# A change to a kernel

A Trainium2 kernel in raw Bass. Each change is traced through the code before it is run; then its result is given, and at the end why.

## The inputs

From the reference program:

~~~python
kernel_name = 'mk_gnn_ffn_d1_gnn_r8_a0ba56'
_drawn_inputs = setup_inputs
def setup_inputs(seed: int=0):
    np.random.seed(seed)
    _w = jnp.asarray
    def _rec_inputs():
        import jax
        import jax.numpy as jnp
        _gk = jax.random.key(seed)
        x = -6.415e-05 + 1 * jax.random.normal(jax.random.fold_in(_gk, 1), (1250, 512), jnp.float32)
        _s = jax.random.randint(jax.random.fold_in(_gk, 2), (10000,), 0, 1250, jnp.int32)
        _d = jax.random.randint(jax.random.fold_in(_gk, 3), (10000,), 0, 1250, jnp.int32)
        _loop = jnp.arange(1250, dtype=jnp.int32)
        src = jnp.concatenate([_s, _d, _loop])
        dst = jnp.concatenate([_d, _s, _loop])
        _o = jnp.argsort(dst, stable=True)
        src = src[_o]
        dst = dst[_o]
        edge_attr_512 = -8.16379e-05 + 0.999858 * jax.random.normal(jax.random.fold_in(_gk, 12), (21250, 512), jnp.float32)
        return (x, src, dst, edge_attr_512)
    x, src, dst, edge_attr_512 = _rec_inputs()
    def _L0_gnn_setup():
        import jax, jax.numpy as jnp
        import numpy as np
        N_NODES = 2500
        N_EDGES = 25000
        N_SEG = 16
        EXTENT = 32
        N_PATHS = 64
        OP_SIZE = N_SEG * EXTENT
        key = jax.random.key(seed)
        k1, k2, k3, k4, k5, k6 = jax.random.split(key, 6)
        x_nodes = jax.random.normal(k1, (N_NODES, OP_SIZE), dtype=jnp.float32)
        x_edges = jax.random.normal(k2, (N_EDGES, OP_SIZE), dtype=jnp.float32)
        path_coeffs = jax.random.normal(k3, (N_PATHS,), dtype=jnp.float32)
        src = jax.random.randint(k4, (N_EDGES,), 0, N_NODES, dtype=jnp.int64)
        dst = jax.random.randint(k5, (N_EDGES,), 0, N_NODES, dtype=jnp.int64)
        path_indices = jax.random.randint(k6, (N_PATHS, 3), 0, N_SEG, dtype=jnp.int64)
        return {'x_nodes': x_nodes, 'x_edges': x_edges, 'path_coeffs': path_coeffs, 'src': src, 'dst': dst, 'path_indices': path_indices}
    _L0_gnn_all = _L0_gnn_setup()
    _L0_gnn_in = {k: v for k, v in _L0_gnn_all.items() if k in ('path_coeffs', 'path_indices')}
    del _L0_gnn_all
    def _L0_ffn_setup():
        import jax, jax.numpy as jnp
        import numpy as np
        FP8_MAX = 448.0
        K, N = (512, 512)
        key = jax.random.key(seed)
        kx, kw = jax.random.split(key)
        x = jax.random.normal(kx, (8, 1024, K), dtype=jnp.float32)
        weight = jax.random.normal(kw, (K, N), dtype=jnp.float32) * 0.02
        return {'x': x, 'weight': weight}
    _L0_ffn_all = _L0_ffn_setup()
    _L0_ffn_in = {k: v for k, v in _L0_ffn_all.items() if k in ('weight',)}
    del _L0_ffn_all
    return {'x': x, 'src': src, 'dst': dst, 'edge_attr_512': edge_attr_512, 'L0_gnn_path_coeffs': _L0_gnn_in['path_coeffs'], 'L0_gnn_path_indices': _L0_gnn_in['path_indices'], 'L0_ffn_weight': _L0_ffn_in['weight']}
def setup_inputs(seed=0):
    import zlib
    import numpy as np
    out = dict(_drawn_inputs(seed))
    spreads = {}
    factors = {}
    for name, (base, spread) in spreads.items():
        noise = np.random.default_rng([zlib.crc32(name.encode()), seed]).standard_normal(out[name].shape)
        drawn = base * np.exp(spread * noise) if base else spread * noise
        out[name] = jnp.asarray(drawn.astype(out[name].dtype))
    for name, factor in factors.items():
        out[name] = (out[name] * factor).astype(out[name].dtype)
    return out
~~~

## The kernel

This version passes the check below. Parts that the changes do not touch are left out, as marked.

~~~python
import concourse.bass as bass
from concourse import mybir
from concourse.alu_op_type import AluOpType as ALU
from contextlib import ExitStack
NODES, EDGES, DIM, PATHS = 1250, 21250, 512, 64
SEGS, EXT = 16, 32
P = 128
QUARTERS, EIGHTH = 4, 8
QCOLS = SEGS * EIGHTH
WIN = 32
WIN_TILES, GROUP_TILES = 3, 12
GROUP_WINS = GROUP_TILES // WIN_TILES
FULL_TILES = EDGES // P
TAIL = EDGES - FULL_TILES * P
GROUPS = -(-(FULL_TILES + 1) // GROUP_TILES)
TILES = GROUPS * GROUP_TILES
WINS = TILES // WIN_TILES
PAIRS = GROUPS // 2
# ... lines 19 to 22 left out
AHEAD = 1
GEN_PASSES = -(-NODES // WIN)
TABLE_ROWS = NODES + WIN
NT = 10
LAST = NODES - (NT - 1) * P
HALF = NT // 2
# ... lines 29 to 38 stand in the diff
            ident_c, cols_c, elem_c, out):
    fp32, bf16, i32 = mybir.dt.float32, mybir.dt.bfloat16, mybir.dt.int32
    ACT = mybir.ActivationFunctionType
    AX = mybir.AxisListType.X
    ctx = ExitStack()
    with ctx:
        def sb(name, shape, dt=fp32):
            return ctx.enter_context(nc.sbuf_tensor(name, shape, dt))
        def pb(name, shape, dt=fp32):
            return ctx.enter_context(nc.psum_tensor(name, shape, dt))
        def sem(name):
            return ctx.enter_context(nc.semaphore(name))
        xn_dram = nc.dram_tensor("xn_dram", [NODES, DIM], fp32, kind="Internal").ap()
        table = nc.dram_tensor("sum_table", [QUARTERS, TABLE_ROWS, QCOLS], fp32, kind="Internal").ap()
        x1 = [sb(f"x1_{b}", [P, GROUP_TILES, DIM]) for b in range(2)]
        x2 = [sb(f"x2_{b}", [P, GROUP_TILES, DIM]) for b in range(2)]
# ... lines 55 to 57 left out
        sums = [sb(f"sums_{s}", [P, GROUP_WINS, CHUNK * EIGHTH]) for s in range(2)]
        sums_T = [sb(f"sums_T_{s}", [P, GROUP_WINS, P]) for s in range(2)]
        rows = [sb(f"rows_{b}", [P, GROUP_WINS, QCOLS]) for b in range(2)]
# ... lines 61 to 65 left out
        base_f = sb("base_f", [P, WINS])
        outside = sb("outside", [P, CHECKS])
# ... lines 68 to 70 left out
        row_near = sb("row_near", [1, WINS], i32)
        row_far_f = sb("row_far_f", [1, WINS])
        row_far = sb("row_far", [1, WINS], i32)
# ... lines 74 to 77 left out
        i3_sb = sb("i3_sb", [P, CHUNKS], i32)
        coef_sb = sb("coef_sb", [P, CHUNKS])
        i3_col = sb("i3_col", [P, CHUNKS])
        combine = sb("combine", [P, CHUNKS, QCOLS])
# ... lines 82 to 88 stand in the diff
        mv = sb("mv", [P, NT, 2])
        var_e = sb("var_e", [P, NT])
        std = sb("std", [P, NT])
        inv = sb("inv", [P, NT])
        quot = sb("quot", [P, NT])
        rstd = sb("rstd", [P, NT])
# ... lines 95 to 101 stand in the diff
        scale = sb("scale", [P, 2])
        scale_inv = sb("scale_inv", [P, 2])
        out_scale = sb("out_scale", [P, 1])
        nodes0 = prod[0][:, :, :, :].rearrange("p t q e -> p (t q e)")[:, 0:NT * DIM]\
            .rearrange("p (t c) -> p t c", c=DIM)
        normed0 = prod[1][:, :, :, :].rearrange("p t q e -> p (t q e)")[:, 0:NT * DIM]\
            .rearrange("p (t c) -> p t c", c=DIM)
        w_sb, w_tmp, w_exp = (sb(name, [P, QUARTERS, DIM])[:, :, :] for name in ("w_sb", "w_tmp", "w_exp"))
        nodes1 = x1[0][:, 0:NT, :]
        y = x2[0][:, 0:NT, :]
        expo = x2[1][:, 0:NT, :]
        yq = prod[0][:, :, :, :].rearrange("p t q e -> p (t q e)")[:, 0:NT * DIM // 2]\
            .bitcast(bf16).rearrange("p (t c) -> p t c", c=DIM)
        yqT = prod[0][:, :, :, :].rearrange("p t q e -> p (t q e)")[:, NT * DIM // 2:NT * DIM]\
            .bitcast(bf16).rearrange("p (t k c) -> p t k c", k=4, c=P)
        res = normed0
        acc = [pb(f"acc_{s}", [P, GROUP_WINS, CHUNK * EIGHTH]) for s in range(2)]
        turn = [pb(f"turn_{s}", [P, GROUP_WINS, P]) for s in range(2)]
# ... lines 120 to 127 stand in the diff
        s_src_in = sem("s_src_in")
        s_paths = sem("s_paths")
        s_weight = sem("s_weight")
        s_init = sem("s_init")
        s_dve = sem("s_dve")
# ... lines 133 to 135 left out
        s_normed_out = sem("s_normed_out")
# ... lines 137 to 144 left out
        s_zero = sem("s_zero")
        s_x1 = [sem(f"s_x1_{b}") for b in range(2)]
        s_x2 = [sem(f"s_x2_{b}") for b in range(2)]
# ... lines 148 to 155 left out
        s_rows = [sem(f"s_rows_{b}") for b in range(2)]
        s_added = [sem(f"s_added_{b}") for b in range(2)]
        s_rows_free = [sem(f"s_rows_free_{b}") for b in range(2)]
        s_far = sem("s_far")
# ... lines 160 to 167 stand in the diff
        s_mx1 = sem("s_mx1")
        s_mxb = sem("s_mxb")
        s_norm = sem("s_norm")
        s_y = sem("s_y")
# ... lines 172 to 175 left out
        s_yq = sem("s_yq")
        s_yT = sem("s_yT")
        s_yTc = sem("s_yTc")
        s_mm = sem("s_mm")
# ... lines 180 to 186 stand in the diff
                near()
# ... lines 188 to 193 stand in the diff
            sp.dma_start(dst_sb[:, :], dst_t).then_inc(s_dst, 16)
            for i, (t0, t1) in enumerate(X_CUTS):
                full = min(t1, NT - 1)
                sp.dma_start(nodes0[:, t0:full, :],
# ... lines 198 to 203 stand in the diff
                             edges[bass.ds(row, MAIN_TILES * P), :].rearrange("(t p) c -> p t c", p=P))\
                    .then_inc(s_x2[b], 16)
                if not tail:
                    sp.dma_start(x2[b][:, MAIN_TILES:GROUP_TILES, :],
                                 edges[bass.ds(row + MAIN_TILES * P, 2 * P), :]
                                 .rearrange("(t p) c -> p t c", p=P)).then_inc(s_x2[b], 16)
                else:
                    sp.dma_start(x2[b][:, MAIN_TILES:GROUP_TILES, :],
                                 edges[EDGES - P:EDGES, :].rearrange("(o p) c -> p o c", o=1)
# ... lines 213 to 219 stand in the diff
                    for b in range(2):
                        sp.wait_ge(s_prod[1], AHEAD + (n * PAIRS + it) * CHUNKS + (2 * b - 2))
                        load(2 * it + b, b)
                with sp.Fori(1, PAIRS - 1) as it:
                    step(it)
                for b in range(2):
                    sp.wait_ge(s_prod[1], AHEAD + (n * PAIRS + PAIRS - 1) * CHUNKS + (2 * b - 2))
                    load(GROUPS - 2 + b, b, tail=(b == 1))
            def far(p):
                edge_pass(p)
                sp.wait_ge(s_rows_free[1], AHEAD + (p + 1) * PAIRS)
                sp.sem_inc(s_waited_sp, 1)
            def near():
                edge_pass(0)
                sp.wait_ge(s_prod[1], AHEAD + (PAIRS - 1) * CHUNKS + CHUNKS // 2)
                sp.wait_ge(s_rows_free[0], AHEAD + PAIRS)
                sp.wait_ge(s_rows_free[1], AHEAD + PAIRS - 1)
            sp.wait_ge(s_flag, 1)
# ... lines 238 to 248 stand in the diff
                sp.dma_start(out[t * P:t * P + n, :], res[0:n, t, :]).then_inc(s_out, 16)
            sp.wait_ge(s_out, 16 * NT)
        @block.gpsimd
        def _(pool):
            def take_wait():
                pool.sem_inc(s_waited_pool, 1)
            def indices(g, b):
                nc.gpsimd.tensor_copy(src_slot[b][:, :], src_sb[:, bass.ds(g * GROUP_TILES, GROUP_TILES)])\
                    .then_inc(s_src, 1)
            def gather(n, it, b):
                pool.wait_ge(s_src, (n * PAIRS + it) * 2 + (b + 1))
                take_wait()
                for t in range(GROUP_TILES):
                    nc.gpsimd.indirect_dma_start(
# ... lines 263 to 285 stand in the diff
                with pool.Fori(1, PAIRS) as it:
                    for b in range(2):
                        k = n * PAIRS + it
                        pool.wait_ge(s_prod[1], AHEAD + k * CHUNKS + (2 * b - 2))
# ... lines 290 to 298 stand in the diff
            nc.gpsimd.memset(row_far_f[:, :], 0.0).then_inc(s_far, 1)
            pool.wait_ge(s_far, 1)
            nc.gpsimd.tensor_copy(row_far[:, :], row_far_f[:, :]).then_inc(s_far, 1)
            pool.wait_ge(s_src_in, 16)
            pool.wait_ge(s_flag, 1)
            pool.wait_ge(s_far, 2)
# ... lines 305 to 314 stand in the diff
                pool.wait_ge(s_far, p * 3 + 4)
                take_wait()
# ... lines 317 to 323 stand in the diff
            def link(ins):
                chain[0] += 1
                ins.then_inc(s_dve, 1)
                dve.wait_ge(s_dve, chain[0])
            def layer_stats(nodes, t0, t1, landed=()):
                tiles = range(t0, t1)
                first = chain[0]
                for t in tiles:
                    if t in landed:
                        dve.wait_ge(*landed[t])
                    chain[0] += 1
                    nc.vector.bn_stats(stats[:, t, :], nodes[:, t, :]).then_inc(s_dve, 1)
                for i, t in enumerate(tiles):
                    dve.wait_ge(s_dve, first + i + 1)
                    chain[0] += 1
                    nc.vector.bn_aggr(mv[:, t, :], stats[:, t, :]).then_inc(s_dve, 1)
                dve.wait_ge(s_dve, chain[0])
                nc.vector.tensor_scalar(var_e[:, t0:t1], mv[:, t0:t1, 1], 1e-5, None, ALU.add).then_inc(s_var, 1)
            def rstd_of(t0, t1, k):
                cs = slice(t0, t1)
                dve.wait_ge(s_std, k)
                link(nc.vector.reciprocal(inv[:, cs], std[:, cs]))
                link(nc.vector.tensor_tensor(quot[:, cs], var_e[:, cs], inv[:, cs], ALU.mult))
                link(nc.vector.tensor_tensor(quot[:, cs], quot[:, cs], std[:, cs], ALU.add))
                link(nc.vector.tensor_scalar(quot[:, cs], quot[:, cs], 0.5, None, ALU.mult))
                link(nc.vector.reciprocal(rstd[:, cs], quot[:, cs]))
# ... lines 350 to 354 left out
            def weight_to_fp8():
# ... lines 356 to 361 left out
                nc.vector.tensor_tensor(wq[:, :, :], w_tmp, w_exp, ALU.subtract).then_inc(s_wmax, 1)
            for s in range(2):
                dve.sem_inc(s_prod[s], AHEAD)
            nc.vector.memset(nodes0[96:P, NT - 1, :], 0.0).then_inc(s_zrow, 1)
            link(nc.vector.memset(ones[:, :], 1.0))
# ... lines 367 to 369 left out
            link(nc.vector.tensor_tensor(rel_near[:, :].rearrange("p (w t) -> p w t", t=WIN_TILES),
                                         dst_f[:, :].rearrange("p (w t) -> p w t", t=WIN_TILES),
                                         small[:, 0:WINS].rearrange("p (w o) -> p w o", o=1)
                                         .broadcast_to((P, WINS, WIN_TILES)), ALU.subtract))
            nc.vector.tensor_copy(row_near[:, :], small[0:1, 0:WINS])
            link(nc.vector.tensor_copy(base_f[:, :], small[:, 0:WINS]))
# ... lines 376 to 387 stand in the diff
            landed = {t0: (s_nodes[i], 16 if i < len(X_CUTS) - 1 else 32) for i, (t0, _) in enumerate(X_CUTS)}
            for h in range(2):
                layer_stats(nodes0, h * HALF, (h + 1) * HALF, landed)
                rstd_of(h * HALF, (h + 1) * HALF, h + 1)
                for t in range(h * HALF, (h + 1) * HALF):
                    last = nc.vector.tensor_scalar(normed0[:, t, :], nodes0[:, t, :], mv[:, t, 0:1],
                                                   rstd[:, t:t + 1], ALU.subtract, ALU.mult)
                last.then_inc(s_normed, 1)
            dve.wait_ge(s_const, 16 * 3)
            link(nc.vector.tensor_copy(rel_far[:, :], dst_f[:, :]))
            for rel in (rel_near, rel_far):
                nc.vector.memset(rel[:, FULL_TILES + 1:TILES], -1e5)
                link(nc.vector.tensor_tensor(rel[:, FULL_TILES:FULL_TILES + 1], rel[:, FULL_TILES:FULL_TILES + 1],
                                             elem[:, 1:2], ALU.add))
            dve.wait_ge(s_paths, 16 * 3)
            nc.vector.tensor_scalar(off_a[:, :], paths_sb[:, :, 0], float(EXT), None, ALU.mult)
            link(nc.vector.tensor_scalar(packed_f[:, :], paths_sb[:, :, 1], float(EXT * 65536), None, ALU.mult))
            link(nc.vector.tensor_tensor(packed_f[:, :], packed_f[:, :], off_a[:, :], ALU.add))
            link(nc.vector.tensor_copy(packed[:, :], packed_f[:, :]))
            link(nc.vector.tensor_scalar(i3_col[:, :], i3_sb[:, :], float(EIGHTH), elem[:, 0:1], ALU.mult, ALU.add))
            for c in range(CHUNKS):
# ... lines 409 to 414 stand in the diff
                                    apply_absolute_value=True).then_inc(s_wmax, 1)
            dve.wait_ge(s_mxT, 1)
            nc.vector.reduce_max(mx_all[:, 1:2], small[0:1, 128:256], AX).then_inc(s_mx1, 1)
# ... lines 418 to 420 left out
            regs = [dve.alloc_register(f"path_{p}") for p in range(PATHS // 2)]
            ra, rb = dve.alloc_register("off_a"), dve.alloc_register("off_b")
            def windows(rel, g, b):
                nc.vector.tensor_tensor(
                    onehot[b][:, :, :],
                    rel[:, bass.ds(g * GROUP_TILES, GROUP_TILES)].rearrange("p (t o) -> p t o", o=1)
                    .broadcast_to((P, GROUP_TILES, WIN)),
                    cols[:, 0:WIN].rearrange("p (o n) -> p o n", o=1).broadcast_to((P, GROUP_TILES, WIN)),
                    ALU.is_equal).then_inc(s_onehot[b], 1)
# ... lines 430 to 432 left out
            def edge_pass(n, rel):
                with dve.Fori(0, PAIRS) as it:
                    k = n * PAIRS + it
                    for b in range(2):
                        load_paths(0)
                        dve.wait_ge(s_x1[b], k * (16 * GROUP_TILES) + 16 * GROUP_TILES)
                        dve.wait_ge(s_x2[b], k * 32 + 32)
                        for c in range(CHUNKS):
                            s = c % 2
                            dve.wait_ge(s_scattered[s], AHEAD + k * CHUNKS + (2 * b + c // 2))
                            if c == 0:
                                windows(rel, 2 * it + b, b)
                            for q in range(CHUNK):
                                r = regs[(c % 2) * CHUNK + q]
                                dve.reg_alu(ra, r, 0xFFFF, ALU.bitwise_and)
                                dve.reg_alu(rb, r, 16, ALU.logical_shift_right)
                                a = dve.snap(ra, min_val=0, max_val=DIM - EXT)
                                bb = dve.snap(rb, min_val=0, max_val=DIM - EXT)
                                last = nc.vector.tensor_tensor(prod[s][:, :, q, :], x1[b][:, :, bass.ds(a, EXT)],
                                                               x2[b][:, :, bass.ds(bb, EXT)], ALU.mult)
                            last.then_inc(s_prod[s], 1)
                            if c == 1:
                                load_paths(2)
            def far(p):
                dve.wait_ge(s_far, p * 3 + 2)
# ... lines 458 to 474 stand in the diff
            nc.vector.reduce_max(mx_all[:, 0:1], small[0:1, 128:256], AX).then_inc(s_mx1, 1)
            dve.wait_ge(s_mxb, 2)
            fp8_scale(0)
# ... lines 478 to 508 stand in the diff
            act.dma_start(src_sb[:, :], src_t).then_inc(s_src_in, 16)
            act.dma_start(ident[:, :], ident_c).then_inc(s_const, 16)
            act.dma_start(cols[:, :], cols_c).then_inc(s_const, 16)
            act.dma_start(elem[:, :], elem_c).then_inc(s_const, 16)
# ... lines 513 to 515 left out
            def roots(k, t0, t1):
                act.wait_ge(s_var, k)
                cs = slice(t0, t1)
                nc.scalar.activation(std[:, cs], var_e[:, cs], ACT.Sqrt).then_inc(s_std, 1)
            roots(1, 0, HALF)
            act.wait_ge(s_normed, 1)
            act.dma_start(xn_dram[0:HALF * P, :].rearrange("(t p) c -> p t c", p=P),
                          normed0[:, 0:HALF, :]).then_inc(s_normed_out, 16)
# ... lines 524 to 526 left out
            act.dma_start(xn_dram[HALF * P:(NT - 1) * P, :].rearrange("(t p) c -> p t c", p=P),
                          normed0[:, HALF:NT - 1, :]).then_inc(s_normed_out, 16)
            act.dma_start(xn_dram[(NT - 1) * P:NODES, :], normed0[0:LAST, NT - 1, :]).then_inc(s_normed_out, 16)
            act.wait_ge(s_zero, 1)
            act.wait_ge(s_x1[0], 16 * GROUP_TILES)
            for q in range(QUARTERS):
                act.dma_start(table[q, NODES:TABLE_ROWS, :], zeros[0:WIN, :]).then_inc(s_table_init, 16)
            act.dma_start(table[:, 0:NODES, :], x_quarters).then_inc(s_table_init, 16)
            act.wait_ge(s_flag, 1)
            for ahead in (*s_sums, *s_sums_T, *s_rows):
                act.sem_inc(ahead, AHEAD)
            def edge_pass(n):
                with act.Fori(0, PAIRS) as it:
                    k = n * PAIRS + it
                    for c in range(BODY_CHUNKS + 1):
                        s = c % 2
                        if c >= 1:
                            act.wait_ge(s_turned[1 - s], k * CHUNKS + ((c - 1) // 2 + 1))
                            nc.scalar.activation(sums_T[1 - s][:, :, :], turn[1 - s][:, :, :], ACT.Copy)\
                                .then_inc(s_sums_T[1 - s], 1)
                        if c < BODY_CHUNKS:
                            act.wait_ge(s_scattered[s], AHEAD + k * CHUNKS + (c // 2 + 1))
                            nc.scalar.activation(sums[s][:, :, :], acc[s][:, :, :], ACT.Copy).then_inc(s_sums[s], 1)
                        if c in (CHUNKS, 2 * CHUNKS):
                            b = c // CHUNKS - 1
                            act.wait_ge(s_combined[b], k + 1)
# ... lines 553 to 584 stand in the diff
                pe.sem_inc(s_scattered[s], AHEAD)
            pe.wait_ge(s_dstf, 1)
            nc.tensor.matmul(small[:, 0:WINS], ones[0:1, :], dst_f[0:1, 0:TILES:WIN_TILES], start=True, stop=True)\
                .then_inc(s_base, 1)
# ... lines 589 to 602 left out
            def scatter(k, b, c):
# ... lines 604 to 606 left out
                pe.wait_ge(s_prod[s], AHEAD + k * CHUNKS + (2 * b + c // 2 + 1))
                pe.wait_ge(s_sums[s], AHEAD + k * CHUNKS + (2 * b + c // 2))
                for t in range(GROUP_TILES):
                    for q in range(QUARTERS):
                        last = nc.tensor.matmul(acc[s][32 * q:32 * q + 32, t // WIN_TILES, :], onehot[b][:, t, :],
                                                prod[s][:, t, :, EIGHTH * q:EIGHTH * q + EIGHTH],
                                                start=(t == 0), stop=(t == GROUP_TILES - 1),
                                                skip_group_check=True)
                last.then_inc(s_scattered[s], 1)
            def turn_chunk(k, c):
                s = c % 2
                pe.wait_ge(s_sums[s], AHEAD + k * CHUNKS + (c // 2 + 1))
                pe.wait_ge(s_sums_T[s], AHEAD + k * CHUNKS + c // 2)
                for w in range(GROUP_WINS):
                    last = nc.tensor.transpose(turn[s][:, w, :], sums[s][:, w, :], ident[:, :])
                last.then_inc(s_turned[s], 1)
            def combine_chunk(k, c):
                s, b, cc = c % 2, c // CHUNKS, c % CHUNKS
                pe.wait_ge(s_sums_T[s], AHEAD + k * CHUNKS + (c // 2 + 1))
                if cc == 0:
                    pe.wait_ge(s_rows[b], AHEAD + k)
                for w in range(GROUP_WINS):
                    last = nc.tensor.matmul(comb[b][:, w, :], sums_T[s][:, w, :], combine[:, cc, :],
                                            start=(cc == 0 and w == 0), stop=(cc == CHUNKS - 1),
                                            skip_group_check=True)
                if cc == CHUNKS - 1:
                    last.then_inc(s_combined[b], 1)
            def edge_pass(n):
                with pe.Fori(0, PAIRS) as it:
                    k = n * PAIRS + it
                    for c in range(BODY_CHUNKS + 1):
                        if c >= 1:
                            turn_chunk(k, c - 1)
                        if c < BODY_CHUNKS:
# ... lines 641 to 661 stand in the diff
                            last = nc.tensor.matmul(ffn_out[t % 4], yqT[:, t, q, :], wq[:, q, :],
                                                    start=(q == 0), stop=(q == QUARTERS - 1))
                        last.then_inc(s_mm, 1)
def kernel(x, src, dst, edge_attr_512, L0_gnn_path_coeffs, L0_gnn_path_indices, L0_ffn_weight):
    import numpy as np
    import concourse.bacc as bacc
    from concourse.bass_utils import run_bass_kernel_spmd
# ... lines 669 to 675 stand in the diff
        "edges": edges,
        "src_t": src[order].reshape(TILES, P).T,
        "dst_t": dst[order].reshape(TILES, P).T,
        "paths": paths,
        "i3_rep": np.repeat(paths[:, 2].reshape(CHUNKS, CHUNK), EIGHTH, 1).T,
        "coef_rep": np.repeat(coef.reshape(CHUNKS, CHUNK), EIGHTH, 1).T,
        "weight_q": weight.reshape(SEGS, QUARTERS, EIGHTH, SEGS, QUARTERS, EIGHTH).transpose(1, 0, 2, 4, 3, 5)
        .reshape(QUARTERS, P, DIM),
        "ident_c": np.eye(P, dtype=np.float32),
        "cols_c": np.tile(np.arange(P, dtype=np.float32), (P, 1)),
        "elem_c": elem.astype(np.float32),
# ... lines 687 to 696 left out
~~~

## The check

Each version is built for the chip and then run in the instruction-level simulator with its race detector on. The run must end, and the outputs must be finite and agree with the reference within bounds. A version can fail by a data race, a semaphore race, a deadlock, NaN or inf, wrong values, a read of memory that it has not written, or a refusal by the build. The simulator fills memory that was never written with NaN and refuses most reads of bytes that still belong to an earlier tile.

## Change 1, to the kernel above

~~~diff
--- before.py
+++ after.py
@@ -29,10 +29,11 @@
 X_CUTS = [(0, 3), (3, HALF), (HALF, 8), (8, NT)]
 EARLY = NT - 1
 LAST_WINS = WINS - GROUP_WINS
-ORDERED = WINS - 2
-CHECKS = TILES + ORDERED + GROUP_WINS
-PAIR = 2
-NPAIRS = NT // PAIR
+CHECKS = TILES + GROUP_WINS
+FIRST_TILES = 5
+UNITS = [(0, 1), (1, 3), (3, 5), (5, 7), (7, 9), (9, NT)]
+NU = len(UNITS)
+Y_BEFORE_ROOT = 4
 FP8_MAX = 448.0
 F32_ROUND = 1.5 * 2.0 ** 20
 def gnn_ffn(nc, x, x_quarters, edges, src_t, dst_t, paths, i3_rep, coef_rep, weight_q,
@@ -82,7 +83,9 @@
         ident = sb("ident", [P, P])
         ident_b = sb("ident_b", [P, P], bf16)
         cols = sb("cols", [P, P])
-        elem = sb("elem", [P, 2])
+        elem = sb("elem", [P, 3])
+        last_at = sb("last_at", [P, GROUP_WINS])
+        place = sb("place", [P, GROUP_WINS, P])
         ones = sb("ones", [P, P])
         zeros = sb("zeros", [P, QCOLS])
         stats = sb("stats", [P, NT, 6])
@@ -95,7 +98,7 @@
         wq = sb("wq", [P, QUARTERS, DIM], bf16)
         mx = sb("mx", [P, 2])
         mx_tile = sb("mx_tile", [P, NT])
-        shift = sb("shift", [P, NT])
+        shift = sb("shift", [P, EARLY])
         mx_all = sb("mx_all", [1, 2])
         mx_bc = sb("mx_bc", [P, 2])
         mx_inv = sb("mx_inv", [P, 2])
@@ -120,8 +123,9 @@
         comb = [pb(f"comb_{b}", [P, GROUP_WINS, QCOLS]) for b in range(2)]
         small = pb("small", [P, 512])
         turn_b = [turn[s][:, :, :].rearrange("p w c -> p (w c)").bitcast(bf16)
-                  .rearrange("p (t q c) -> p t q c", t=PAIR, q=QUARTERS) for s in range(2)]
+                  .rearrange("p (t q c) -> p t q c", t=2, q=QUARTERS) for s in range(2)]
         ffn_out = [t[:, :, :].rearrange("p a b -> p (a b)") for t in (*comb, *acc)]
+        last_sums = [t[:, 0:QCOLS] for t in ffn_out]
         s_const = sem("s_const")
         s_nodes = [sem(f"s_nodes_{i}") for i in range(len(X_CUTS))]
         s_dst = sem("s_dst")
@@ -160,8 +164,9 @@
         s_waited_pool = sem("s_waited_pool")
         s_waited_dve = sem("s_waited_dve")
         s_waited_sp = sem("s_waited_sp")
-        s_table_done = sem("s_table_done")
-        s_back = [sem(f"s_back_{h}") for h in range(2)]
+        s_place = sem("s_place")
+        s_placed = sem("s_placed")
+        s_back = sem("s_back")
         s_zrow = sem("s_zrow")
         s_wmax = sem("s_wmax")
         s_mxT = sem("s_mxT")
@@ -180,7 +185,7 @@
         s_res = sem("s_res")
         s_out = sem("s_out")
         block = ctx.enter_context(nc.Block())
-        def branch_on(eng, near, far):
+        def branch_on(eng, near, far, far_end=None):
             flag = eng.alloc_register("flag")
             eng.load(flag, far_flag[0:1, 0:1])
             with eng.If_eq(flag, 0):
@@ -188,6 +193,8 @@
             with eng.Else():
                 with eng.Fori(0, GEN_PASSES) as p:
                     far(p)
+                if far_end is not None:
+                    far_end()
             eng.nop()
         @block.sync
         def _(sp):
@@ -198,6 +205,12 @@
                              x[t0 * P:full * P, :].rearrange("(t p) c -> p t c", p=P)).then_inc(s_nodes[i], 16)
             sp.wait_ge(s_zrow, 1)
             sp.dma_start(nodes0[0:LAST, NT - 1, :], x[(NT - 1) * P:NODES, :]).then_inc(s_nodes[-1], 16)
+            def load_first():
+                for t0, t1 in ((0, FIRST_TILES), (FIRST_TILES, GROUP_TILES)):
+                    if t0 > 0:
+                        sp.wait_ge(s_normed_out, 16 * 3)
+                    sp.dma_start(x2[0][:, t0:t1, :], edges[t0 * P:t1 * P, :].rearrange("(t p) c -> p t c", p=P))\
+                        .then_inc(s_x2[0], 16)
             def load(g, b, tail=False):
                 row = g * (GROUP_TILES * P)
                 sp.dma_start(x2[b][:, 0:MAIN_TILES, :],
@@ -213,7 +226,7 @@
                                  .broadcast_to((P, 2, DIM))).then_inc(s_x2[b], 16)
             def edge_pass(n):
                 sp.wait_ge(s_prod[1], n * (PAIRS * CHUNKS) + AHEAD)
-                load(0, 0)
+                load_first()
                 sp.wait_ge(s_x1[0], n * (16 * PAIRS * GROUP_TILES) + 16 * GROUP_TILES)
                 load(1, 1)
                 def step(it):
@@ -238,11 +251,9 @@
             branch_on(sp, near, far)
             for q in range(QUARTERS):
                 sp.dma_start(nodes1[:, 0:EARLY, q * QCOLS:(q + 1) * QCOLS],
-                             table[q, 0:EARLY * P, :].rearrange("(t p) c -> p t c", p=P)).then_inc(s_back[0], 16)
-            sp.wait_ge(s_table_done, 1)
-            sp.wait_ge(s_zrow, 2)
+                             table[q, 0:EARLY * P, :].rearrange("(t p) c -> p t c", p=P)).then_inc(s_back, 16)
             sp.dma_start(nodes1[0:LAST, NT - 1, :].rearrange("p (q c) -> p q c", q=QUARTERS),
-                         table[:, EARLY * P:NODES, :].rearrange("q p c -> p q c")).then_inc(s_back[1], 16)
+                         table[:, EARLY * P:NODES, :].rearrange("q p c -> p q c")).then_inc(s_back, 16)
             for t in range(NT):
                 sp.wait_ge(s_res, t + 1)
                 n = P if t < NT - 1 else LAST
@@ -263,23 +274,20 @@
                         out=x1[b][:, t, :], out_offset=None, in_=xn_dram,
                         in_offset=bass.IndirectOffsetOnAxis(ap=src_slot[b][:, t:t + 1], axis=0))\
                         .then_inc(s_x1[b], 16)
-            def add_rows(n, it, b, row_of, regs, steps):
+            def add_rows(n, it, b, row_of, regs):
                 pool.load(regs, row_of[0:1, bass.ds((2 * it + b) * GROUP_WINS, GROUP_WINS)])
                 k = n * PAIRS + it
                 pool.wait_ge(s_table_init, 16 * (1 + QUARTERS))
                 pool.wait_ge(s_rows[b], AHEAD + k + 1)
-                done = 0
-                for step in steps:
-                    for w in step:
-                        row = pool.snap(regs[w], min_val=0, max_val=TABLE_ROWS - WIN)
-                        pool.dma_start(table[:, bass.ds(row, WIN), :], rows[b][:, w, :], accum_op=ALU.add)\
-                            .then_inc(s_added[b], 16)
-                    done += len(step)
-                    pool.wait_ge(s_added[b], k * (16 * GROUP_WINS) + 16 * done)
-                    if done < GROUP_WINS:
+                for w in range(GROUP_WINS):
+                    row = pool.snap(regs[w], min_val=0, max_val=TABLE_ROWS - WIN)
+                    pool.dma_start(table[:, bass.ds(row, WIN), :], rows[b][:, w, :], accum_op=ALU.add)\
+                        .then_inc(s_added[b], 16)
+                    pool.wait_ge(s_added[b], k * (16 * GROUP_WINS) + 16 * (w + 1))
+                    if w < GROUP_WINS - 1:
                         take_wait()
                 pool.sem_inc(s_rows_free[b], 1)
-            def edge_pass(n, row_of, regs, steps):
+            def edge_pass(n, row_of, regs, last_slots):
                 for b in range(2):
                     indices(b, b)
                     gather(n, 0, b)
@@ -290,9 +298,9 @@
                         take_wait()
                         indices(2 * it + b, b)
                         gather(n, it, b)
-                        add_rows(n, it - 1, b, row_of, regs, steps)
-                for b in range(2):
-                    add_rows(n, PAIRS - 1, b, row_of, regs, steps)
+                        add_rows(n, it - 1, b, row_of, regs)
+                for b in last_slots:
+                    add_rows(n, PAIRS - 1, b, row_of, regs)
             for b in range(2):
                 pool.sem_inc(s_rows_free[b], AHEAD)
             nc.gpsimd.memset(zeros[:, :], 0.0).then_inc(s_zero, 1)
@@ -305,10 +313,10 @@
             pool.wait_ge(s_normed_out, 16 * 3)
             regs = [pool.alloc_register(f"row_{w}") for w in range(GROUP_WINS)]
             def near():
-                edge_pass(0, row_near, regs, steps=((0, 2), (1, 3)))
+                edge_pass(0, row_near, regs, last_slots=(0,))
             def far(p):
                 pool.wait_ge(s_ready, 1)
-                edge_pass(p, row_far, regs, steps=((0,), (1,), (2,), (3,)))
+                edge_pass(p, row_far, regs, last_slots=(0, 1))
                 nc.gpsimd.tensor_scalar(rel_far[:, :], rel_far[:, :], float(-WIN), None, ALU.add).then_inc(s_far, 1)
                 nc.gpsimd.tensor_scalar(row_far_f[:, :], row_far_f[:, :], float(WIN), None, ALU.add)\
                     .then_inc(s_far, 1)
@@ -317,7 +325,6 @@
                 nc.gpsimd.tensor_copy(row_far[:, :], row_far_f[:, :]).then_inc(s_far, 1)
                 pool.wait_ge(s_far, p * 3 + 5)
             branch_on(pool, near, far)
-            pool.nop().then_inc(s_table_done, 1)
         @block.vector
         def _(dve):
             chain = [0]
@@ -376,12 +383,8 @@
             nc.vector.tensor_scalar(outside[:, 0:TILES], rel_near[:, :], 0.0, None, ALU.is_lt)
             link(nc.vector.tensor_scalar(above[:, :], rel_near[:, :], float(WIN - 1), None, ALU.is_gt))
             nc.vector.tensor_tensor(outside[:, 0:TILES], outside[:, 0:TILES], above[:, :], ALU.add)
-            link(nc.vector.tensor_tensor(outside[:, TILES:TILES + ORDERED], base_f[:, 2:WINS], base_f[:, 0:ORDERED],
-                                         ALU.subtract))
-            nc.vector.tensor_scalar(outside[:, TILES:TILES + ORDERED], outside[:, TILES:TILES + ORDERED],
-                                    float(WIN), None, ALU.is_lt)
-            link(nc.vector.tensor_scalar(outside[:, TILES + ORDERED:CHECKS], base_f[:, LAST_WINS:WINS],
-                                         float(EARLY * P), None, ALU.is_lt))
+            link(nc.vector.tensor_scalar(outside[:, TILES:CHECKS], base_f[:, LAST_WINS:WINS], float(EARLY * P), None,
+                                         ALU.is_lt))
             nc.vector.reduce_sum(outside_n[:, :], outside[:, :], AX).then_inc(s_outside, 1)
             dve.wait_ge(s_outside_sum, 1)
             nc.vector.tensor_copy(far_flag[:, :], small[0:1, 64:65]).then_inc(s_flag, 1)
@@ -409,6 +412,11 @@
                 last = nc.vector.tensor_scalar(combine[:, c, :], cols[:, :], i3_col[:, c:c + 1], coef_sb[:, c:c + 1],
                                                ALU.is_equal, ALU.mult)
             last.then_inc(s_combine, 1)
+            link(nc.vector.tensor_scalar(last_at[:, :], base_f[:, LAST_WINS:WINS], elem[:, 2:3], None, ALU.add))
+            for w in range(GROUP_WINS):
+                last = nc.vector.tensor_scalar(place[:, w, :], cols[:, :], last_at[:, w:w + 1], None, ALU.is_equal)
+            last.then_inc(s_place, 1)
+            nc.vector.memset(mx_tile[:, :], 0.0)
             nc.vector.tensor_copy(ident_b[:, :], ident[:, :]).then_inc(s_ready, 1)
             dve.wait_ge(s_weight, 16)
             nc.vector.tensor_reduce(mx[:, 1:2], w_sb.rearrange("p a b -> p (a b)"), AX, ALU.max,
@@ -458,17 +466,28 @@
                 dve.sem_inc(s_waited_dve, 1)
                 edge_pass(p, rel_far)
             branch_on(dve, lambda: edge_pass(0, rel_near), far)
-            nc.vector.memset(nodes1[96:P, NT - 1, :], 0.0).then_inc(s_zrow, 1)
-            for h, (t0, t1) in enumerate(((0, EARLY), (EARLY, NT))):
-                layer_stats(nodes1, t0, t1, {t0: (s_back[h], 16 * QUARTERS if h == 0 else 16)})
-                rstd_of(t0, t1, 3 + h)
-                nc.vector.scalar_tensor_tensor(out=shift[:, t0:t1], in0=mv[:, t0:t1, 0], scalar=-1.0,
-                                               in1=rstd[:, t0:t1], op0=ALU.mult, op1=ALU.mult).then_inc(s_norm, 1)
-                for t in range(t0, t1):
-                    dve.wait_ge(s_y, t + 1)
-                    nc.vector.tensor_reduce(mx_tile[:, t:t + 1], y[:, t, :], AX, ALU.max,
-                                            apply_absolute_value=True).then_inc(s_dve, 1)
-                    chain[0] += 1
+            def row_max(t, n):
+                chain[0] += 1
+                nc.vector.tensor_reduce(mx_tile[0:n, t:t + 1], y[0:n, t, :], AX, ALU.max,
+                                        apply_absolute_value=True).then_inc(s_dve, 1)
+            dve.wait_ge(s_back, 16 * (QUARTERS + 1))
+            layer_stats(nodes1, 0, EARLY)
+            rstd_of(0, EARLY, 3)
+            nc.vector.scalar_tensor_tensor(out=shift[:, :], in0=mv[:, 0:EARLY, 0], scalar=-1.0,
+                                           in1=rstd[:, 0:EARLY], op0=ALU.mult, op1=ALU.mult).then_inc(s_norm, 1)
+            dve.wait_ge(s_placed, QUARTERS)
+            for q in range(QUARTERS):
+                part = nodes1[0:LAST, NT - 1, q * QCOLS:(q + 1) * QCOLS]
+                last = nc.vector.tensor_tensor(part, part, last_sums[q][0:LAST, :], ALU.add)
+            link(last)
+            layer_stats(nodes1, EARLY, NT)
+            rstd_of(EARLY, NT, 4)
+            link(nc.vector.tensor_scalar(y[:, NT - 1, :], nodes1[:, NT - 1, :], mv[:, NT - 1, 0:1],
+                                         rstd[:, NT - 1:NT], ALU.subtract, ALU.mult))
+            row_max(NT - 1, LAST)
+            for t in range(EARLY):
+                dve.wait_ge(s_y, t + 1)
+                row_max(t, P)
             dve.wait_ge(s_dve, chain[0])
             nc.vector.reduce_max(mx[:, 0:1], mx_tile[:, :], AX).then_inc(s_wmax, 1)
             dve.wait_ge(s_mxT, 2)
@@ -478,31 +497,31 @@
             nc.vector.scalar_tensor_tensor(out=out_scale[:, :], in0=scale_inv[:, 0:1], scalar=-1.0,
                                            in1=scale_inv[:, 1:2], op0=ALU.mult, op1=ALU.mult).then_inc(s_xscale, 1)
             def clip(i):
-                ts = slice(PAIR * i, PAIR * i + PAIR)
+                ts = slice(*UNITS[i])
                 dve.wait_ge(s_v, i + 1)
                 link(nc.vector.tensor_scalar(y[:, ts, :], y[:, ts, :], FP8_MAX, -FP8_MAX, ALU.min, ALU.max))
                 nc.vector.tensor_scalar(expo[:, ts, :].bitcast(i32), y[:, ts, :].bitcast(i32), 0x7F800000, None,
                                         ALU.bitwise_and).then_inc(s_expo, 1)
-            def round_pair(i):
-                ts = slice(PAIR * i, PAIR * i + PAIR)
+            def round_unit(i):
+                ts = slice(*UNITS[i])
                 dve.wait_ge(s_magic, i + 1)
                 link(nc.vector.scalar_tensor_tensor(out=y[:, ts, :], in0=expo[:, ts, :], scalar=F32_ROUND * 2.0 ** -6,
                                                     in1=y[:, ts, :], op0=ALU.max, op1=ALU.add))
                 nc.vector.scalar_tensor_tensor(out=yq[:, ts, :], in0=expo[:, ts, :], scalar=F32_ROUND * 2.0 ** -6,
                                                in1=y[:, ts, :], op0=ALU.max, op1=ALU.subtract).then_inc(s_yq, 1)
             def results(i):
-                for t in range(PAIR * i, PAIR * i + PAIR):
+                for t in range(*UNITS[i]):
                     dve.wait_ge(s_mm, t + 1)
                     nc.vector.scalar_tensor_tensor(out=res[:, t, :], in0=ffn_out[t % 4], scalar=out_scale[:, 0:1],
                                                    in1=nodes1[:, t, :], op0=ALU.mult, op1=ALU.add).then_inc(s_res, 1)
             clip(0)
-            for i in range(NPAIRS):
-                if i + 1 < NPAIRS:
+            for i in range(NU):
+                if i + 1 < NU:
                     clip(i + 1)
-                round_pair(i)
+                round_unit(i)
                 if i >= 2:
                     results(i - 2)
-            for i in range(NPAIRS - 2, NPAIRS):
+            for i in range(NU - 2, NU):
                 results(i)
         @block.scalar
         def _(act):
@@ -553,32 +572,35 @@
                             act.wait_ge(s_rows_free[b], AHEAD + k)
                             nc.scalar.activation(rows[b][:, :, :], comb[b][:, :, :], ACT.Copy).then_inc(s_rows[b], 1)
             branch_on(act, lambda: edge_pass(0), edge_pass)
-            for h, (t0, t1) in enumerate(((0, EARLY), (EARLY, NT))):
-                roots(3 + h, t0, t1)
-                act.wait_ge(s_norm, h + 1)
-                for t in range(t0, t1):
-                    nc.scalar.activation(y[:, t, :], nodes1[:, t, :], ACT.Identity, bias=shift[:, t:t + 1],
-                                         scale=rstd[:, t:t + 1]).then_inc(s_y, 1)
+            roots(3, 0, EARLY)
+            act.wait_ge(s_norm, 1)
+            for t in range(EARLY):
+                if t == Y_BEFORE_ROOT:
+                    roots(4, EARLY, NT)
+                nc.scalar.activation(y[:, t, :], nodes1[:, t, :], ACT.Identity, bias=shift[:, t:t + 1],
+                                     scale=rstd[:, t:t + 1]).then_inc(s_y, 1)
             def scaled(i):
-                ts = slice(PAIR * i, PAIR * i + PAIR)
+                ts = slice(*UNITS[i])
                 nc.scalar.activation(y[:, ts, :], y[:, ts, :], ACT.Copy, scale=scale[:, 0:1]).then_inc(s_v, 1)
             def magic(i):
-                ts = slice(PAIR * i, PAIR * i + PAIR)
+                ts = slice(*UNITS[i])
                 act.wait_ge(s_expo, i + 1)
                 nc.scalar.activation(expo[:, ts, :], expo[:, ts, :], ACT.Copy, scale=F32_ROUND).then_inc(s_magic, 1)
             def turned(i):
                 act.wait_ge(s_yT, i + 1)
-                nc.scalar.activation(yqT[:, PAIR * i:PAIR * i + PAIR, :, :], turn_b[i % 2], ACT.Copy).then_inc(s_yTc, 1)
+                t0, t1 = UNITS[i]
+                nc.scalar.activation(yqT[:, t0:t1, :, :], turn_b[i % 2][:, 0:t1 - t0, :, :], ACT.Copy)\
+                    .then_inc(s_yTc, 1)
             act.wait_ge(s_xscale, 1)
             scaled(0)
             scaled(1)
-            for i in range(NPAIRS):
+            for i in range(NU):
                 magic(i)
-                if i + 2 < NPAIRS:
+                if i + 2 < NU:
                     scaled(i + 2)
                 if i >= 1:
                     turned(i - 1)
-            turned(NPAIRS - 1)
+            turned(NU - 1)
         @block.tensor
         def _(pe):
             for s in range(2):
@@ -641,21 +663,39 @@
                             scatter(k, c // CHUNKS, c % CHUNKS)
                         if c >= 1:
                             combine_chunk(k, c - 1)
-            branch_on(pe, lambda: edge_pass(0), edge_pass)
+            def near():
+                edge_pass(0)
+                pe.wait_ge(s_rows[1], AHEAD + PAIRS)
+                pe.wait_ge(s_place, 1)
+                for w in range(GROUP_WINS):
+                    for q in range(QUARTERS):
+                        ps = slice(WIN * q, WIN * q + WIN)
+                        done = nc.tensor.matmul(last_sums[q], place[ps, w, :], rows[1][ps, w, :],
+                                                start=(w == 0), stop=(w == GROUP_WINS - 1))
+                        if w == GROUP_WINS - 1:
+                            done.then_inc(s_placed, 1)
+            def far_end():
+                pe.wait_ge(s_zero, 1)
+                pe.wait_ge(s_rows[1], AHEAD + GEN_PASSES * PAIRS)
+                for q in range(QUARTERS):
+                    nc.tensor.matmul(last_sums[q], zeros[:, :], zeros[:, :], start=True, stop=True)\
+                        .then_inc(s_placed, 1)
+            branch_on(pe, near, edge_pass, far_end)
             spread_max(0, 3)
-            for i in range(NPAIRS + 1):
-                if i < NPAIRS:
+            for i in range(NU + 1):
+                if i < NU:
                     pe.wait_ge(s_yq, i + 1)
                     if i >= 2:
                         pe.wait_ge(s_yTc, i - 1)
-                    for h in range(PAIR):
+                    t0, t1 = UNITS[i]
+                    for t in range(t0, t1):
                         for q in range(QUARTERS):
-                            last = nc.tensor.transpose(turn_b[i % 2][:, h, q, :],
-                                                       yq[:, PAIR * i + h, q * P:(q + 1) * P], ident_b[:, :])
+                            last = nc.tensor.transpose(turn_b[i % 2][:, t - t0, q, :], yq[:, t, q * P:(q + 1) * P],
+                                                       ident_b[:, :])
                     last.then_inc(s_yT, 1)
                 if i >= 1:
                     pe.wait_ge(s_yTc, i)
-                    for t in range(PAIR * (i - 1), PAIR * i):
+                    for t in range(*UNITS[i - 1]):
                         if t >= 4:
                             pe.wait_ge(s_res, t - 3)
                         for q in range(QUARTERS):
@@ -669,7 +709,8 @@
     x, src, dst, edges, coef, paths, weight = (np.asarray(a) for a in (
         x, src, dst, edge_attr_512, L0_gnn_path_coeffs, L0_gnn_path_indices, L0_ffn_weight))
     order = np.concatenate([np.arange(FULL_TILES * P)] + [np.arange(EDGES - P, EDGES)] * 2)
-    elem = np.stack([np.arange(P) % EIGHTH, np.where(np.arange(P) < P - TAIL, -1e5, 0.0)], 1)
+    elem = np.stack([np.arange(P) % EIGHTH, np.where(np.arange(P) < P - TAIL, -1e5, 0.0),
+                     np.arange(P) % WIN - EARLY * P], 1)
     arrays = {
         "x": x,
         "x_quarters": x.reshape(NODES, SEGS, QUARTERS, EIGHTH).transpose(2, 0, 1, 3).reshape(QUARTERS, NODES, QCOLS),
~~~

### Trace

1. Hunks in order.
 - Constants: `ORDERED`, `PAIR`, `NPAIRS` go; `CHECKS` = 172; `UNITS` is six ranges.
 - SBUF: `elem` [P,3], new `last_at` and `place`, `shift` [P,9].
 - PSUM: `last_sums` views columns 0:128 of comb0, comb1, acc0, acc1.
 - Semaphores: `s_place` and `s_placed` in, `s_table_done` out, `s_back` single. `branch_on` gains `far_end`.
 - SP: `load_first` splits x2[0]; table read-back loses two waits.
 - Pool: `add_rows` waits per window; near skips the last slot; the nop goes.
 - DVE: the order check goes; `place` and `mx_tile` are written; the tail is rebuilt; units replace pairs.
 - ACT: `roots(4)` moves inside the y loop; units.
 - PE: near adds the place matmuls, far adds zero matmuls; units.
 - Host: a third `elem` column.

2. Numbers: FULL_TILES=166, TAIL=2, GROUPS=14, TILES=168, WINS=56, PAIRS=7, LAST_WINS=52, LAST=98, EARLY=9. `coef_rep` fills 128 partitions at EIGHTH=8, so CHUNK=16 and CHUNKS=4. comb and acc are 4*128 fp32, 2 KiB, one bank each.

3. Does dropping the order check let window adds overlap? Each accumulating DMA is followed by `pool.wait_ge(s_added[b], k * 64 + 16 * (w + 1))`: 16, 32, 48, 64 for k=0 and 400 to 448 for k=6, slot 0. One add is in flight at a time, slots included. The Trainium skill's DMA page says an accumulate beside another access of its bytes loses writes until the earlier semaphore is awaited; that wait is there. Overlapping windows are harmless.

4. Free counts in near. Pool increments `s_rows_free[0]` 1+7=8 times and `s_rows_free[1]` 1+6=7. SP waits for 8 and for 7. ACT's rows[1] copy for k=6 needs 1+6=7. All are reached, and none is exceeded by a missing add. Group 13's rows stay in rows[1], which nothing rewrites.

5. Is the table read-back ordered without `s_table_done`? Every `sem_inc(s_rows_free)` follows the add waits, so SP's waits of 8 and 7 cover every near add. In far, pass p ends with slot 1 and SP waits for 1+(p+1)*7. The destination x1[0] is free after `s_prod[1]` >= 1+24+2=27, the slot-0 products of the last pair.

6. The memset of nodes1[96:128] is gone. Who owns rows 98 to 127 of tile 9? x1[0] tile 9 was filled by the gather of group 12, awaited by DVE through `s_x1[0]`. The rows are finite normalised node rows. Their statistics and y are finite. `row_max(NT - 1, LAST)` leaves them out, and `mx_tile` is zeroed first, so `reduce_max` reads 0 there. The transpose reads finite data and `out` takes only 0:98. No NaN and no effect on the scale.

7. Place arithmetic. `last_at[p,w]` = base + p%32 - 1152. `place[p,w,c]` is 1 where c equals it. rows[1] partition 32q+j holds quarter q, node base+j, since acc writes at `32 * q` and the turn and combine keep that axis. The matmul over partitions 32q..32q+31 sends row j to output base-1152+j, and quarter q lands in `last_sums[q]`, added to columns q*128. The flag check demands base >= 1152 for the last four windows; otherwise far runs. Window 52 starts at edge 19968, near node 1175. Columns past 127 simply match nothing.

8. PSUM bits and banks. For each q, start at w=0 and stop at w=3 in its own bank, so a start cannot clear another group. Could row tiles collide? The Trainium skill's PSUM page forbids two row tiles in one bank at once; row tile q only writes bank q. The row starts 0/32/64/96 are legal there. Earlier readers: ACT's comb1 copy is awaited by `s_rows[1]` >= 8, ACT's comb0 copy precedes it on a FIFO engine, and the acc copies were awaited by `turn_chunk` through `s_sums`. `s_place` covers `place`.

9. DVE waits `s_placed` >= 4: near gives one per q at w=3, far gives four from `far_end`, whose `s_rows[1]` target 1+40*7=281 ACT reaches. Later ffn matmuls on these banks need `s_yTc`, behind `s_xscale`, behind this DVE read.

10. Flag vector: columns 0:168 and 168:172 are both written, the second linked before `reduce_sum`; 172 columns leave no gap. `elem[:, 2:3]` is used after the three `s_const` loads, and `base_f` was linked.

11. `load_first`: tiles 0:5 and 5:12 cover rows 0:640 and 640:1536, two increments of 16, matching `k * 32 + 32`. Deadlock over `s_normed_out` 48? ACT issues those three stores before its waits on `s_zero` and `s_x1[0]`; they depend on DVE and the node loads, issued earlier by SP. Lines 524 to 526 are left out, but the printed dependences contain nothing from x2. Closed.

12. DVE and ACT in the norm tail. `s_back` totals 80 and is awaited whole. ACT runs root 3, waits `s_norm` 1, does y 0..3, then needs `s_var` 4. DVE reaches it through `s_placed` and the statistics, before any `s_y` wait. DVE then needs `s_std` 4, given by `roots(4)`. No cycle. y tile 9 is written by DVE and linked before `row_max`; ACT touches only tiles 0..8. `row_max` counts `chain` once for each increment. x2[0] was last read by DVE's own products.

13. Units pipeline: i=0 takes token 0, i=3 takes 5,6, i=5 takes 9. `results(i-2)` at DVE step i needs PE step i-1, whose `s_yq` i is already given and whose `s_yTc` i-1 comes from ACT step i-1. Token 4 needs `s_res` 1, given at DVE step 2; token 6 needs 3, given at step 3; token 8 needs 5, given at step 4; token 9 needs 6, and step 5 gives 7. `results` 4 and 5 follow the loop. `turn_b[i%2]` is rewritten only after `s_yTc` i-1, the copy of unit i-2. The slice `0:t1 - t0` matches units of one.

14. Space: `place` adds 2048 bytes and `outside` shrinks 216. The large buffers (x1, x2, prod 147456; weights 28672; sums, rows, onehot, combine 17408; constants, index tiles and place about 10 KiB) come to about 200 KiB, with small tiles a little more, against about 208. Not all names are printed.

15. Aliases: yq on prod[0] and res on prod[1] are written after `s_xscale`; DVE passed `s_placed` before it, so all scatters are over.

16. Forecast: no fault survives. The riskiest new access is the four-bank place matmul and its DVE read, closed by `pe.wait_ge(s_rows[1], AHEAD + PAIRS)` and `dve.wait_ge(s_placed, QUARTERS)`. Residual doubt rests on space and a builder rule for the 32-row operands.

Verdict before the run: it passes the check (chance of passing: 86 in 100).

### Result

The version passed the check.

## Why change 1 passed

A near version failed with a data race:

~~~text
PsumBankConflict: PSUM bank conflict (core 0): PE WRITE(comb_0) and the earlier PE WRITE(comb_0) both use PSUM bank 4, partitions 0-31, and nothing orders them: the earlier instruction is PE instruction #3144 and engine PE is only synchronized with PE instructions through #3140. PSUM collision: two Tensor Engine matmuls from different row tiles (stationary operands at SBUF partitions 0 and 32, tiling mode 32x128) write the same PSUM bank quadrant (partitions 0-127 and 0-127) without ordering. The PE array runs different row tiles of one tiling mode concurrently; on trn2 this is NRT error 1004 (PSUM_COLLISION) at 4 or more fp32 columns per matmul and silently wrong sums at 1-2 columns.
[cut]
~~~

From that version to this one:

~~~diff
--- before.py
+++ after.py
@@ -125,6 +125,6 @@
         turn_b = [turn[s][:, :, :].rearrange("p w c -> p (w c)").bitcast(bf16)
                   .rearrange("p (t q c) -> p t q c", t=2, q=QUARTERS) for s in range(2)]
-        last_sums = comb[0][:, :, :].rearrange("p w c -> p (w c)")
         ffn_out = [t[:, :, :].rearrange("p a b -> p (a b)") for t in (*comb, *acc)]
+        last_sums = [t[:, 0:QCOLS] for t in ffn_out]
         s_const = sem("s_const")
         s_nodes = [sem(f"s_nodes_{i}") for i in range(len(X_CUTS))]
@@ -476,7 +476,9 @@
             nc.vector.scalar_tensor_tensor(out=shift[:, :], in0=mv[:, 0:EARLY, 0], scalar=-1.0,
                                            in1=rstd[:, 0:EARLY], op0=ALU.mult, op1=ALU.mult).then_inc(s_norm, 1)
-            dve.wait_ge(s_placed, 1)
-            link(nc.vector.tensor_tensor(nodes1[0:LAST, NT - 1, :], nodes1[0:LAST, NT - 1, :], last_sums[0:LAST, :],
-                                         ALU.add))
+            dve.wait_ge(s_placed, QUARTERS)
+            for q in range(QUARTERS):
+                part = nodes1[0:LAST, NT - 1, q * QCOLS:(q + 1) * QCOLS]
+                last = nc.vector.tensor_tensor(part, part, last_sums[q][0:LAST, :], ALU.add)
+            link(last)
             layer_stats(nodes1, EARLY, NT)
             rstd_of(EARLY, NT, 4)
@@ -666,18 +668,17 @@
                 pe.wait_ge(s_rows[1], AHEAD + PAIRS)
                 pe.wait_ge(s_place, 1)
-                for q in range(QUARTERS):
-                    ps = slice(WIN * q, WIN * q + WIN)
-                    for w in range(GROUP_WINS):
-                        last = nc.tensor.matmul(last_sums[:, q * QCOLS:(q + 1) * QCOLS], place[ps, w, :],
-                                                rows[1][ps, w, :], start=(w == 0 and q == 0),
-                                                stop=(w == GROUP_WINS - 1), skip_group_check=True)
-                last.then_inc(s_placed, 1)
+                for w in range(GROUP_WINS):
+                    for q in range(QUARTERS):
+                        ps = slice(WIN * q, WIN * q + WIN)
+                        done = nc.tensor.matmul(last_sums[q], place[ps, w, :], rows[1][ps, w, :],
+                                                start=(w == 0), stop=(w == GROUP_WINS - 1))
+                        if w == GROUP_WINS - 1:
+                            done.then_inc(s_placed, 1)
             def far_end():
                 pe.wait_ge(s_zero, 1)
                 pe.wait_ge(s_rows[1], AHEAD + GEN_PASSES * PAIRS)
                 for q in range(QUARTERS):
-                    last = nc.tensor.matmul(last_sums[:, q * QCOLS:(q + 1) * QCOLS], zeros[:, :], zeros[:, :],
-                                            start=(q == 0), stop=True, skip_group_check=True)
-                last.then_inc(s_placed, 1)
+                    nc.tensor.matmul(last_sums[q], zeros[:, :], zeros[:, :], start=True, stop=True)\
+                        .then_inc(s_placed, 1)
             branch_on(pe, near, edge_pass, far_end)
             spread_max(0, 3)
~~~

The place most easily broken is the matmul of the last four windows. `ps = slice(WIN * q, WIN * q + WIN)` starts the operands at partitions 0, 32, 64 and 96, so the four values of q are four row tiles, each writing output partitions 0 to 127. The deciding rule, in the PSUM page of the Trainium skill and in the message, is that different row tiles of one tiling mode must not write one bank quadrant without ordering.

`last_sums = [t[:, 0:QCOLS] for t in ffn_out]` gives each q its own bank: comb_0, comb_1, acc_0, acc_1. All four windows of one q share a row tile and one bank, and `start=(w == 0)` opens a single group there.

The near version made `last_sums` a view of `comb[0]` alone and looped q outside w. Its message names two writes of comb_0 in bank 4, row tiles at partitions 0 and 32. The pair is likely the last q=0 matmul, or one close to it, against a q=1 matmul. Disjoint columns did not help.

The hand-over holds too: `pe.wait_ge(s_rows[1], AHEAD + PAIRS)` frees the banks, each q increments `s_placed` at its last window, and DVE waits for `QUARTERS`. The zero matmuls of `far_end` span all rows, so they form no set of row tiles.

The trace in hindsight. The forecast was right. Step 8 decided it: it asked about row tiles and closed the question with "row tile q only writes bank q", which is exactly what separates this version from the near one. Step 16 cites only the `s_rows[1]` and `s_placed` waits as the closing lines; the bank split was argued in step 8.

Step 5 is false where it says "Every `sem_inc(s_rows_free)` follows the add waits": the two priming calls `pool.sem_inc(s_rows_free[b], AHEAD)` come before any add. The other 7 on slot 0 and 6 on slot 1 do follow, so targets 8 and 7 still cover the near adds.

Step 14's total rested on names not all printed. The result settles that space and the 32-row operands are accepted by the build. It settles nothing about a chip.

To carry over. When a matmul is split over operand slices that start at different 32-partition offsets, check that the row tiles of one tiling mode write different PSUM banks or quadrants, or are ordered; disjoint columns of one bank quadrant are not enough.
